# A change to a kernel

A Trainium2 kernel in raw Bass. Each change is traced through the code before it is run; then its result is given, and at the end why.

## The inputs

From the reference program:

~~~python
kernel_name = 'mk_decoder_postln_d1_seqx_r4_b64eb7'
~~~

The reference program's inputs, by name, type and shape:

~~~text
x: float32 [16, 256, 256]
ctx_1024: float32 [16, 256, 256]
L0_attn_w_qkv: float32 [768, 256]
L0_attn_w_out: float32 [256, 256]
L0_xattn_wq_w: float32 [256, 256]
L0_xattn_wq_b: float32 [256]
L0_xattn_wk_w: float32 [256, 256]
L0_xattn_wk_b: float32 [256]
L0_xattn_wv_w: float32 [256, 256]
L0_xattn_wv_b: float32 [256]
L0_ffn_router_prob: float32 [4, 512, 4]
L0_ffn_norm_w: float32 [256]
L0_ffn_norm_b: float32 [256]
L0_ffn_q_w: float32 [256, 256]
L0_ffn_q_b: float32 [256]
L0_ffn_k_w: float32 [256, 256]
L0_ffn_k_b: float32 [256]
L0_ffn_v_w: float32 [256, 256]
L0_ffn_v_b: float32 [256]
L0_ffn_o_w: float32 [256, 256]
L0_ffn_o_b: float32 [256]
~~~

## The kernel

This version passes the check below. Parts that the changes do not touch are left out, as marked.

~~~python
from contextlib import ExitStack
import concourse.bass as bass
from concourse import mybir
F32 = mybir.dt.float32
BF16 = mybir.dt.bfloat16
ALU = mybir.AluOpType
ACT = mybir.ActivationFunctionType
AX = mybir.AxisListType
NB, S, D = 16, 256, 256
P = 128
H1, D1 = 16, D // 16
H3, D3 = 8, D // 8
PREFIX = 16
EPS = 1e-5
NEG = -1.0e30
Q1_PARTS, K1_PARTS = (0, 0, 1, 1, 0, 2), (0, 1, 0, 1, 2, 0)
Q3_PARTS, K3_PARTS = ((0, 0, 1), (1, 0, 2)), ((0, 1, 0), (1, 2, 0))
MROW = 96
NESTED = ((128, 0, 0, 128), (64, 0, 128, 192), (32, 0, 192, 256), (128, 1, 0, 64))
NESTED_OUT = ((0, 128, 0, 0, 128), (0, 64, 0, 128, 256), (0, 64, 1, 0, 64), (64, 128, 1, 0, 32))
Q3_USED = (256, 192, 128, 128, 64, 64, 64, 64)
T3_BANKS = (((0, 0), (1, 256), (4, 448)), ((2, 0), (3, 128), (5, 256), (6, 320), (7, 384)))
T3_COLS = (512, 448)
LAG = {"P": 0, "A": 1, "B": 2, "C1": 2, "C": 3}
CONST_COLS = {}
# ... lines 26 to 30 left out
CONST_W = _at
def build(nc, xT, x, ctxT, consts, w1_qkvT, w1_oT, w2_qT, w2_kT, w2_vT, b2, bv2, w3_qT, w3_kT, w3_vT,
          w3_oT, b3, bv3, bo3, out):
    with ExitStack() as ctx:
        def sb(name, shape, dt=F32):
            return ctx.enter_context(nc.sbuf_tensor(name, shape, dt))
        def psum(name, shape):
            return ctx.enter_context(nc.psum_tensor(name, shape, F32))
        def sem(name):
            return ctx.enter_context(nc.semaphore(name))
        parts1_dram = nc.dram_tensor("parts1_dram", [6, D, S], BF16, kind="Internal").ap()
        parts3_dram = nc.dram_tensor("parts3_dram", [6, D, S], BF16, kind="Internal").ap()
        W1 = sb("W1", [P, 2, 3 * D])
        W1o = sb("W1o", [P, 2, D])
        W2q, W2k, W2v = sb("W2q", [P, 2, D]), sb("W2k", [P, 2, D]), sb("W2v", [P, 2, D])
# ... lines 46 to 51 left out
        CST = sb("CST", [P, CONST_W])
        ident = CST[:, CONST_COLS["ident"][0]:CONST_COLS["ident"][1]]
        identb = sb("identb", [P, P], BF16)
        MASKS = {"mask_q0": ("causal",) * 4, "mask_k0": ("bandT",) * 2}
# ... lines 56 to 61 left out
        XT = sb("XT", [P, 2, S])
        XR = sb("XR", [P, 2, D])
# ... lines 64 to 73 left out
        OT1 = sb("OT1", [P, 2, S])
        Y1, X1 = sb("Y1", [P, 2, D]), sb("X1", [P, 2, D])
        CT = sb("CT", [P, 2, S])
        X1T, Q2, K2 = sb("X1T", [P, 2, S]), sb("Q2", [P, 2, S]), sb("K2", [P, 2, S])
        V2 = sb("V2", [P, 2, D])
        nmax2, bias2 = sb("nmax2", [P, 2]), sb("bias2", [P, 2])
        sum2, rsum2 = sb("sum2", [P, 2]), sb("rsum2", [P, 2])
        P2, PT2 = sb("P2", [P, 3, P]), sb("PT2", [P, 3, P])
        Y2, X2, Z2 = sb("Y2", [P, 2, D]), sb("X2", [P, 2, D]), sb("Z2", [P, 2, D])
        XN = sb("XN", [P, 2, S])
        parts3 = sb("parts3", [P, 2, 3, 2, S], BF16)
        rest3 = sb("rest3", [P, 2, 2 * S])
# ... lines 86 to 93 left out
        Y3, OUT = sb("Y3", [P, 2, D]), sb("OUT", [P, 2, D])
# ... lines 95 to 106 left out
        xT_in, x_in, ctxT_in = sem("xT_in"), sem("x_in"), sem("ctxT_in")
        q_out1, k_out1, q_out3, k_out3 = (sem(n) for n in ("q_out1", "k_out1", "q_out3", "k_out3"))
        stacks1_in, stacks3_in = sem("stacks1_in"), sem("stacks3_in")
        out_stored = sem("out_stored")
        const_ready, pool_ready = sem("const_ready"), sem("pool_ready")
        proj1, scores1, mrows1, scoresT1, pv1, attn1 = (
            sem(n) for n in ("proj1", "scores1", "mrows1", "scoresT1", "pv1", "attn1"))
        proj2, attn2 = sem("proj2"), sem("attn2")
        proj3, scores3, mrows3, scoresT3, pv3, attn3 = (
            sem(n) for n in ("proj3", "scores3", "mrows3", "scoresT3", "pv3", "attn3"))
        high1, mid1, exp1 = sem("high1"), sem("mid1"), sem("exp1")
        act2, pT2 = sem("act2"), sem("pT2")
        v1_ready, xn_ready = sem("v1_ready"), sem("xn_ready")
        x1_ready, x2_ready, z2_ready, out_ready = (
            sem(n) for n in ("x1_ready", "x2_ready", "z2_ready", "out_ready"))
        high3, mid3, exp3 = sem("high3"), sem("mid3"), sem("exp3")
        low1, low3, y3_ready, select1 = sem("low1"), sem("low3"), sem("y3_ready"), sem("select1")
        rstd_ready = [sem(f"rstd_ready{i}") for i in range(4)]
        evac1, max1, msplit1, mcopy1, norm1, ln1 = (
            sem(n) for n in ("evac1", "max1", "msplit1", "mcopy1", "norm1", "ln1"))
        vev2, rec2, max2, ln2, ln2b = sem("vev2"), sem("rec2"), sem("max2"), sem("ln2"), sem("ln2b")
        evac3, max3, msplit3, mcopy3, norm3, ln3 = (
            sem(n) for n in ("evac3", "max3", "msplit3", "mcopy3", "norm3", "ln3"))
        N_EV1, N_EV3, N_ACT2, N_LN1, N_LN2, N_LN2B, N_LN3 = 2, 5, 7, 8, 8, 6, 10
        N_SC1, N_SC3, N_T1, N_T3 = 12, 5, 12, 4
        FILLS = {"A2_0": ("r0", "A", max1, N_SC1, N_SC1 - 1), "A2_1": ("r1", "A", max1, N_SC1, N_SC1),
                 "K2": ("m0", "B", act2, N_ACT2, 2), "X1T": ("m1", "B", act2, N_ACT2, 3),
                 "Q2": ("m0", "B", act2, N_ACT2, 5),
                 "C2_0": ("r0", "C", max3, N_SC3, N_SC3), "C2_1": ("r1", "C", max3, N_SC3, N_SC3 - 1),
                 "Pq": ("m1", "P", evac1, N_EV1, 1), "S2": ("m0", "B", act2, N_ACT2, 7),
                 "mT1": ("r0", "A", mcopy1, 2, 1), "Pk": ("r1", "P", evac1, N_EV1, 2),
                 "V2": ("m1", "B", vev2, 1, 1), "mT3": ("r0", "C", mcopy3, 2, 1),
                 "PT2": ("m0", "B", pT2, 1, 1), "Y2": ("r1", "B", ln2, N_LN2, 2),
                 "Pv": ("m1", "P", v1_ready, 2, 2), "C4": ("r0", "C", ln3, N_LN3, 4),
                 "Z": ("m0", "C1", xn_ready, 4, 4), "C1q": ("r1", "C1", evac3, N_EV3, 2),
                 "C1k": ("r0", "C1", evac3, N_EV3, 4), "A4": ("m0", "A", ln1, N_LN1, 2),
                 "C1v": ("m1", "C1", evac3, N_EV3, 5)}
        BANKS = {"m0": misc[:, 0, :], "m1": misc[:, 1, :], "r0": row_ps[:, 0, :], "r1": row_ps[:, 1, :]}
        def bank_of(fill):
            return BANKS[FILLS[fill][0]]
        def fixed(t):
            return type(t) is int
        def on(stage, t):
            return not fixed(t) or 0 <= t - LAG[stage] < NB
        def wait(eng, s, n):
            if not fixed(n) or n > 0:
                eng.wait_ge(s, n)
        def bank_free(pe, t, fill):
            order = list(FILLS)
            n = order.index(fill)
            same = [m for m in range(len(order)) if FILLS[order[m]][0] == FILLS[fill][0]]
            if not fixed(t):
                m = same[same.index(n) - 1]
                _, stage, s, per, after = FILLS[order[m]]
                pe.wait_ge(s, (t - LAG[stage] - (0 if m < n else 1)) * per + after)
                return
            for m in same:
                _, stage, s, per, after = FILLS[order[m]]
                seq = min(t - LAG[stage] - (0 if m < n else 1), NB - 1)
                if seq >= 0:
                    pe.wait_ge(s, seq * per + after)
        def steps(eng, run):
            for t in range(4):
                run(t, t % 2)
            with eng.Fori(4, NB - 1, 2) as t:
                run(t, 0)
                run(t + 1, 1)
            for t in range(NB, NB + LAG["C"]):
                run(t, t % 2)
        def wait_weights(eng, t):
            if fixed(t) and t == 1:
                eng.wait_ge(weights_in, 16 * 6)
            if fixed(t) and t == 2:
                eng.wait_ge(weights3_in, 16 * 10)
# ... lines 181 to 184 left out
            def load(dst, src, landed):
                sp.dma_start(dst, src).then_inc(landed, 16)
            def load_weights(pairs, landed):
                for dst, src in pairs:
                    load(dst[:], src.rearrange("(k p) o -> p k o", p=P), landed)
# ... lines 190 to 195 left out
            def load_weights3():
                load_weights(((W3q, w3_qT), (W3k, w3_kT), (W3v, w3_vT), (W3o, w3_oT)), weights3_in)
                load(B3[:], b3, weights3_in)
                load(B3v[:], bv3.partition_broadcast(P), weights3_in)
                sp.wait_ge(pool_ready, 8)
                for r0, r1, tile, f0, f1 in NESTED_OUT:
                    load(B3o[r0:r1, tile, f0:f1], bo3[f0:f1].partition_broadcast(r1 - r0), weights3_in)
            def run(t, odd):
                p, a, b, c1, c = (t - LAG[x] for x in ("P", "A", "B", "C1", "C"))
                def count(n):
                    return n if fixed(n) else sp.snap(n)
                def bounce_out(scratch, parts, i, wrote):
                    sp.dma_start(scratch[3 * i:3 * i + 3].rearrange("s (m p) t -> p s m t", p=P),
                                 parts[:, i, :, :, :]).then_inc(wrote, 16)
                def stack(dst, scratch, which, width, landed):
                    for r, part in enumerate(which):
                        sp.dma_start(dst[width * r:width * r + width, :, :], scratch[part].rearrange(
                            "(h d) t -> d h t", d=width)).then_inc(landed, 16)
# ... lines 214 to 250 left out
        def _(pool):
            for zeroed in (V1, XN, OT3, nmax3, nmaxp3, B3o):
                nc.gpsimd.memset(zeroed[:], 0.0).then_inc(pool_ready, 1)
            nc.gpsimd.memset(ones32[:], 1.0).then_inc(pool_ready, 1)
            nc.gpsimd.memset(minus_half[:], -0.5).then_inc(pool_ready, 1)
            pool.wait_ge(pool_ready, 8)
            def select(t, j):
                a = t - LAG["A"]
                g, f = j // 3, j % 3
                pool.wait_ge(exp1, N_T1 * a + j + 1)
                nc.gpsimd.tensor_tensor(pool_fence[:, j:j + 1], minus_half[:, 0:1], minus_half[:, 0:1], ALU.add)
                p = PT1[:, g % 2, f, :]
                if f < 2:
                    p = p.rearrange("p (u w q) -> p u w q", u=2, w=2)[:, :, 0, :]
                else:
                    p = p.rearrange("p (u q) -> p u q", u=4)
                nc.gpsimd.affine_select(p, p, [[0, 2 if f < 2 else 4], [1, P]], ALU.is_ge, fill_zero, base=0,
                                        channel_multiplier=-1).then_inc(select1, 1)
            fill_zero = pool.to_reg(0.0)
            def low_part(rest, parts, mid, low, i, n):
                pool.wait_ge(mid, n)
                nc.gpsimd.tensor_tensor(parts[:, i, 2, :, :].rearrange("p m t -> p (m t)"), rest[:, i, :],
                                        parts[:, i, 1, :, :].rearrange("p m t -> p (m t)"),
                                        ALU.subtract).then_inc(low, 1)
            def root(i, ready, n, seq):
                pool.wait_ge(ready, n)
                nc.gpsimd.tensor_tensor(rstd[:, i, :], vare[:, i, :], minus_half[:], ALU.pow)\
                    .then_inc(rstd_ready[i], 1)
                pool.wait_ge(rstd_ready[i], 2 * seq + 1)
                nc.gpsimd.tensor_tensor(shift[:, i, :], nmean[:, i, :], rstd[:, i, :], ALU.mult)\
                    .then_inc(rstd_ready[i], 1)
            def run(t, odd):
                wait_weights(pool, t)
                p, a, b, c1, c = (t - LAG[x] for x in ("P", "A", "B", "C1", "C"))
                if on("B", t):
                    root(0, ln1, N_LN1 * b + N_LN1, b)
                if on("P", t):
                    for i in range(2):
                        low_part(rest1, parts1, mid1, low1, i, 2 * p + i + 1)
                for j in range(N_T1):
                    if on("A", t):
                        select(t, j)
                    if on("B", t) and j == 1:
                        root(1, ln2, N_LN2 * b + N_LN2, b)
                    if on("B", t) and j == 5:
                        root(2, ln2b, N_LN2B * b + N_LN2B, b)
                    if on("C", t) and j == 8:
                        root(3, ln3, N_LN3 * c + N_LN3, c)
                if on("C1", t):
                    for i in range(2):
                        low_part(rest3, parts3, mid3, low3, i, 2 * c1 + i + 1)
                if on("C1", t):
                    pool.wait_ge(x2_ready, 2 * c1 + 2)
                    if on("C", t):
                        pool.wait_ge(out_ready, 2 * c + 2)
                    nc.gpsimd.tensor_tensor(Y3[:], X2[:], B3o[:], ALU.add).then_inc(y3_ready, 1)
                    pool.wait_ge(y3_ready, 2 * c1 + 1)
                    nc.gpsimd.tensor_tensor(Y3[:], Y3[:], X2[:], ALU.add).then_inc(y3_ready, 1)
            steps(pool, run)
        @block.scalar
        def _(act):
            def mid_part(rest, parts, evac, n, mid, i):
                act.wait_ge(evac, n)
                nc.scalar.activation(parts[:, i, 1, :, :].rearrange("p m t -> p (m t)"), rest[:, i, :],
                                     ACT.Copy).then_inc(mid, 1)
            def norm_end(i, y, dst, seq, ready):
                act.wait_ge(rstd_ready[i], 2 * seq + 2)
                for q in range(2):
                    nc.scalar.activation(dst[:, q, :], y[:, q, :], ACT.Identity, bias=shift[:, i, q:q + 1],
                                         scale=rstd[:, i, q:q + 1]).then_inc(ready, 1)
            def biased(dst, i, fill):
                for m in range(2):
                    nc.scalar.activation(dst[:, m, :], bank_of(fill)[:, m * S:m * S + S],
                                         ACT.Identity, bias=B2[:, i, m:m + 1]).then_inc(act2, 1)
            def high_part(t, i, fill):
                act.wait_ge(proj1, 3 * t + 1 + i)
                nc.scalar.activation(parts1[:, i, 0, :, :].rearrange("p m t -> p (m t)"), bank_of(fill),
                                     ACT.Copy).then_inc(high1, 1)
            def run(t, odd):
                wait_weights(act, t)
                b = t - LAG["B"]
                if on("P", t) and not (fixed(t) and t == 0):
                    act.wait_ge(proj1, 3 * t)
                    act.dma_start(XT[:], xT[:, :, bass.ds(t * S, S)]).then_inc(xT_in, 16)
                if on("B", t):
                    act.wait_ge(proj2, 5 * b + 1)
                    biased(K2, 1, "K2")
                    norm_end(0, Y1, X1, b, x1_ready)
                    act.wait_ge(proj2, 5 * b + 2)
                    nc.scalar.activation(X1T[:].rearrange("p m t -> p (m t)"), bank_of("X1T"),
                                         ACT.Copy).then_inc(act2, 1)
                    act.wait_ge(proj2, 5 * b + 3)
                    biased(Q2, 0, "Q2")
                if on("P", t):
                    high_part(t, 0, "Pq")
                    mid_part(rest1, parts1, evac1, N_EV1 * t + 1, mid1, 0)
                if on("B", t):
                    act.wait_ge(max2, 3 * b + 3)
                    for q, (lo, hi) in enumerate(((0, 128), (128, 384))):
                        nc.scalar.activation(P2[:].rearrange("p c k -> p (c k)")[:, lo:hi],
                                             bank_of("S2")[:, lo:hi], ACT.Exp,
                                             bias=bias2[:, q:q + 1], scale=1.0 / 16.0,
                                             accum_out=sum2[:, q:q + 1]).then_inc(act2, 1)
                if on("P", t):
                    high_part(t, 1, "Pk")
                    mid_part(rest1, parts1, evac1, N_EV1 * t + 2, mid1, 1)
                if on("B", t):
                    act.wait_ge(attn2, 2 * b + 1)
                    nc.scalar.activation(PT2[:].rearrange("p c k -> p (c k)"), bank_of("PT2")[:, 0:384],
                                         ACT.Copy).then_inc(pT2, 1)
                if on("C", t):
                    c = t - LAG["C"]
                    for j in range(N_T3):
                        act.wait_ge(scoresT3, N_T3 * c + j + 1)
                        n = T3_COLS[j % 2]
                        nc.scalar.activation(PT3[:, j // 2, j % 2, 0:n], col_ps[:, j % 2, 0:n], ACT.Exp,
                                             scale=1.0 / 16.0).then_inc(exp3, 1)
                a, c = t - LAG["A"], t - LAG["C"]
                for j in range(N_T1):
                    if on("A", t):
                        act.wait_ge(scoresT1, N_T1 * a + j + 1)
                        if j % 3 == 0:
                            wait(act, pv1, 4 * a - 1 + j // 3)
                        nc.scalar.activation(PT1[:, (j // 3) % 2, j % 3, :], col_ps[:, j % 2, :], ACT.Exp,
                                             scale=0.25).then_inc(exp1, 1)
                    if on("B", t) and j == 2:
                        norm_end(1, Y2, X2, b, x2_ready)
                    if on("B", t) and j == 7:
                        norm_end(2, X2, Z2, b, z2_ready)
                    if on("C", t) and j == 9:
                        wait(act, out_stored, 16 * c)
                        norm_end(3, Y3, OUT, c, out_ready)
                if on("C1", t):
                    c = t - LAG["C1"]
                    act.wait_ge(proj3, 4 * c + 1)
                    for rows, k, t0, t1 in NESTED:
                        nc.scalar.activation(XN[0:rows, k, t0:t1], bank_of("Z")[0:rows, k * S + t0:k * S + t1],
                                             ACT.Identity, bias=B3[0:rows, 1, k:k + 1],
                                             scale=B3[0:rows, 0, k:k + 1]).then_inc(xn_ready, 1)
                if on("P", t):
                    act.wait_ge(proj1, 3 * t + 3)
                    if on("A", t):
                        act.wait_ge(pv1, 4 * a + 4)
                    elif fixed(t) and t == 0:
                        act.wait_ge(pool_ready, 1)
                    v = bank_of("Pv").rearrange("p (kg w u d) -> p kg w u d", kg=4, w=2, u=4)
                    dst = V1[:].rearrange("p k (g w u) e -> p (k g) w u e", g=2, w=2)
                    for w in range(2):
                        nc.scalar.activation(dst[:, :, w, :, D1 * w:D1 * w + D1], v[:, :, w, :, :],
                                             ACT.Copy).then_inc(v1_ready, 1)
                if on("C1", t):
                    for i in range(2):
                        act.wait_ge(proj3, 4 * c + 2 + i)
                        for m in range(2):
                            nc.scalar.activation(parts3[:, i, 0, m, :], bank_of(("C1q", "C1k")[i])[:, m * S:m * S + S],
                                                 ACT.Identity, bias=B3[:, 2 + i, m:m + 1]).then_inc(high3, 1)
                        mid_part(rest3, parts3, evac3, N_EV3 * c + 2 + 2 * i, mid3, i)
            steps(act, run)
        @block.vector
        def _(dve):
            dve.wait_ge(consts_in, 16)
            cst = lambda n, lo=0, hi=P: CST[lo:hi, CONST_COLS[n][0]:CONST_COLS[n][1]]
            nc.vector.tensor_copy(identb[:], ident).then_inc(const_ready, 1)
# ... lines 414 to 421 left out
            def norm(i, y, s, base, n):
                for q in range(2):
                    nc.vector.bn_stats(stats[:, i, q, :], y[:, q, :]).then_inc(s, 1)
                dve.wait_ge(s, base + n + 2)
                nc.vector.memset(fence[:, N_SC1 + i:N_SC1 + i + 1], 0.0)
                for q in range(2):
                    nc.vector.bn_aggr(mv[:, i, q, :], stats[:, i, q, :]).then_inc(s, 1)
                dve.wait_ge(s, base + n + 4)
                nc.vector.tensor_scalar(vare[:, i, :], mv[:, i, :, 1], EPS, None, ALU.add).then_inc(s, 1)
                nc.vector.tensor_scalar(nmean[:, i, :], mv[:, i, :, 0], -1.0, None, ALU.mult).then_inc(s, 1)
            def split_max(nmax, nmaxp, heads, maxes, n_max, split, base):
                dve.wait_ge(maxes, n_max)
                nc.vector.tensor_copy(nmaxp[:, :, 0:heads], nmax[:]).then_inc(split, 1)
                dve.wait_ge(split, base + 1)
                nc.vector.tensor_tensor(nmaxp[:, :, heads:2 * heads], nmax[:], nmaxp[:, :, 0:heads],
                                        ALU.subtract).then_inc(split, 1)
            def copy_max(mrow, fill, ready, n, copied):
                dve.wait_ge(ready, n)
                nc.vector.tensor_copy(mrow[MROW:P, :], bank_of(fill)[MROW:P, :].bitcast(BF16)[:, 0:S])\
                    .then_inc(copied, 1)
            def spread_max(mrow, dst, heads, copied, n):
                dve.wait_ge(copied, n)
                nc.vector.tensor_copy(dst, mrow[MROW:P, :].unsqueeze(1).broadcast_to([32, heads, S]))\
                    .then_inc(copied, 1)
            def row_maxima(j, heads, dst, scores, n, done):
                dve.wait_ge(scores, n)
                nc.vector.tensor_reduce(dst, row_ps[:, j % 2, :].rearrange("p (h k) -> p h k", h=heads),
                                        AX.X, ALU.max, negate=True).then_inc(done, 1)
            def masked_maxima(j, nmax, scores, n):
                dve.wait_ge(scores, n)
                nc.vector.memset(fence[:, j:j + 1], 0.0)
                for u in range(2):
                    h = 2 * (j - 4) + u
                    last = nc.vector.tensor_tensor_reduce(
                        unused[:, h, :], row_ps[:, j % 2, u * S:u * S + S], mask_last[:], -1.0, 3.0e38,
                        ALU.add, ALU.min, nmax[:, 1, h:h + 1])
                last.then_inc(max1, 1)
            def rest1_of(t, i, fill):
                dve.wait_ge(high1, 2 * t + i + 1)
                nc.vector.tensor_tensor(rest1[:, i, :], bank_of(fill), parts1[:, i, 0, :, :].rearrange(
                    "p m t -> p (m t)"), ALU.subtract).then_inc(evac1, 1)
            def rest3_of(c1, i, fill):
                dve.wait_ge(high3, 4 * c1 + 2 * i + 2)
                for m in range(2):
                    nc.vector.scalar_tensor_tensor(
                        out=rest3[:, i, m * S:m * S + S], in0=bank_of(fill)[:, m * S:m * S + S],
                        scalar=B3[:, 2 + i, m:m + 1], in1=parts3[:, i, 0, m, :],
                        op0=ALU.add, op1=ALU.subtract).then_inc(evac3, 1)
            def add_row(dst, fill, row, done):
                nc.vector.tensor_tensor(dst[:], bank_of(fill).rearrange("p (m f) -> p m f", m=2),
                                        row[:].unsqueeze(1).broadcast_to([P, 2, D]), ALU.add).then_inc(done, 1)
            def divide1(a, half):
                dve.wait_ge(pv1, 4 * a + 2 * half + 2)
                nc.vector.reciprocal(rsum1[:, half, :], acc[:, half, 1, :]).then_inc(norm1, 1)
                dve.wait_ge(norm1, 4 * a + 2 * half + 1)
                nc.vector.tensor_tensor(OT1[:, half, :], acc[:, half, 0, :], rsum1[:, half, :],
                                        ALU.mult).then_inc(norm1, 1)
            def run(t, odd):
# ... lines 480 to 483 left out
                for j in range(N_SC1):
                    if on("A", t) and j < 4:
                        row_maxima(j, 4, nmax1[:, 0, 4 * j:4 * j + 4], scores1, N_SC1 * a + j + 1, max1)
                    elif on("A", t):
                        masked_maxima(j, nmax1, scores1, N_SC1 * a + j + 1)
                    if on("B", t) and j == 1:
                        dve.wait_ge(ln1, N_LN1 * b + 2)
                        norm(0, Y1, ln1, N_LN1 * b, 2)
                if on("A", t):
                    split_max(nmax1, nmaxp1, H1, max1, N_SC1 * a + N_SC1, msplit1, 2 * a)
                if on("C", t):
                    for j in range(N_SC3):
                        row_maxima(j, 2, nmax3[:, 0, 2 * j:2 * j + 2] if j < 4 else nmax3[:, 1, 0:2],
                                   scores3, N_SC3 * c + j + 1, max3)
                    split_max(nmax3, nmaxp3, H3, max3, N_SC3 * c + N_SC3, msplit3, 2 * c)
                if on("P", t):
                    rest1_of(t, 0, "Pq")
                if on("A", t):
                    copy_max(mrow1, "mT1", mrows1, a + 1, mcopy1)
                if on("B", t):
                    dve.wait_ge(proj2, 5 * b + 4)
                    for q, (lo, hi) in enumerate(((0, 128), (128, 384))):
                        nc.vector.tensor_reduce(nmax2[:, q:q + 1], bank_of("S2")[:, lo:hi], AX.X, ALU.max,
# ... lines 507 to 514 left out
                if on("B", t):
                    dve.wait_ge(proj2, 5 * b + 5)
                    add_row(V2, "V2", B2v, vev2)
                if on("A", t):
                    spread_max(mrow1, Q1[MROW:P, 1 - odd, :, :], H1, mcopy1, 2 * a + 1)
                if on("B", t):
                    dve.wait_ge(act2, N_ACT2 * b + 7)
                    nc.vector.reciprocal(rsum2[:], sum2[:]).then_inc(rec2, 1)
                    dve.wait_ge(rec2, b + 1)
# ... lines 524 to 526 left out
                        nc.vector.scalar_tensor_tensor(out=Y2[:, q, :], in0=bank_of("Y2")[:, q * D:q * D + D],
                                                       scalar=rsum2[:, q:q + 1], in1=X1[:, q, :],
                                                       op0=ALU.mult, op1=ALU.add).then_inc(ln2, 1)
# ... lines 530 to 542 left out
                if on("C", t):
                    dve.wait_ge(attn3, c + 1)
                    dve.wait_ge(y3_ready, 2 * c + 2)
                    for r0, r1, tile, f0, f1 in NESTED_OUT:
                        nc.vector.tensor_tensor(Y3[r0:r1, tile, f0:f1], bank_of("C4")[r0:r1, tile * D + f0:tile * D + f1],
                                                Y3[r0:r1, tile, f0:f1], ALU.add).then_inc(ln3, 1)
                    dve.wait_ge(ln3, N_LN3 * c + 4)
                    norm(3, Y3, ln3, N_LN3 * c, 4)
                if on("A", t):
# ... lines 552 to 558 left out
                if on("A", t):
                    dve.wait_ge(attn1, a + 1)
                    dve.wait_ge(x_in, 16 * a + 16)
                    for q in range(2):
                        nc.vector.tensor_tensor(Y1[:, q, :], bank_of("A4")[:, q * D:q * D + D], XR[:, q, :],
                                                ALU.add).then_inc(ln1, 1)
                if on("C1", t):
                    dve.wait_ge(proj3, 4 * c1 + 4)
                    add_row(V3, "C1v", B3v, evac3)
            steps(dve, run)
        @block.tensor
        def _(pe):
            mm = nc.tensor.matmul
            def tokens_by_feature(fill, w, xt, i, cols=S):
                m, k = i // 2, i % 2
                n = S if k == 0 else cols
                return mm(bank_of(fill)[:, m * S:m * S + n], w[:, k, m * P:m * P + P], xt[:, k, 0:n],
                          start=(k == 0), stop=(k == 1), skip_group_check=True)
            def features_by_token(fill, w, xt):
                for q in range(2):
                    for k in range(2):
                        last = mm(bank_of(fill)[:, q * D:q * D + D], xt[:, k, q * P:q * P + P], w[:, k, 0:D],
                                  start=(k == 0), stop=(k == 1))
                return last
            def turn(fill, src):
                for k in range(2):
                    for q in range(2):
                        last = nc.tensor.transpose(bank_of(fill)[:, k * S + q * P:k * S + q * P + P],
                                                   src[:, q, k * P:k * P + P], ident)
                return last
            def project(t, fill, ready, n, w, xt, i, done):
                if i == 0:
                    pe.wait_ge(ready, n)
                    bank_free(pe, t, fill)
                last = tokens_by_feature(fill, w, xt, i)
                if i == 3:
                    last.then_inc(done, 1)
            def Z(t):
                c = t - LAG["C1"]
                pe.wait_ge(z2_ready, 2 * c + 2)
                bank_free(pe, t, "Z")
                turn("Z", Z2).then_inc(proj3, 1)
            def C1_qk(t):
                c = t - LAG["C1"]
                pe.wait_ge(xn_ready, 4 * c + 4)
                for fill, w in (("C1q", W3q), ("C1k", W3k)):
                    bank_free(pe, t, fill)
                    for i in range(4):
                        last = tokens_by_feature(fill, w, XN, i, P)
                    last.then_inc(proj3, 1)
            def C1_v(t):
                bank_free(pe, t, "C1v")
                bank = bank_of("C1v")
                mm(bank[:, 0:D], XN[:, 0, 0:P], W3v[:, 0, :], start=True, stop=False)
                mm(bank[:, 0:D], XN[:, 1, 0:P], W3v[:, 1, :], start=False, stop=True)
                mm(bank[:, D:2 * D], XN[:, 0, P:S], W3v[:, 0, :], start=True, stop=True).then_inc(proj3, 1)
            def A2_scores(t, j, q1, k1):
                a = t - LAG["A"]
                bank = row_ps[:, j % 2, :]
                if j == 0:
                    pe.wait_ge(stacks1_in, 192 * a + 192)
                if j >= 2:
                    pe.wait_ge(max1, N_SC1 * a + j - 1)
                else:
                    bank_free(pe, t, ("A2_0", "A2_1")[j])
                if j < 4:
                    mm(bank, identb[:], masks["mask_q0"][:], start=True, stop=False)
                    for u in range(4):
                        h = 4 * j + u
                        last = mm(bank[:, u * P:u * P + P], q1[0:MROW, h, 0:P], k1[0:MROW, h, 0:P],
                                  start=False, stop=(u == 3))
                else:
                    for u in range(2):
                        h = 2 * (j - 4) + u
                        last = mm(bank[:, u * S:u * S + S], q1[0:MROW, h, P:S], k1[0:MROW, h, :],
                                  start=True, stop=True)
                last.then_inc(scores1, 1)
            def C2_scores(t, j):
                c = t - LAG["C"]
                if j == 0:
                    pe.wait_ge(stacks3_in, 192 * c + 192)
                if j >= 2:
                    pe.wait_ge(max3, N_SC3 * c + j - 1)
                else:
                    bank_free(pe, t, ("C2_0", "C2_1")[j])
                q, h0 = (0, 2 * j) if j < 4 else (1, 0)
                for u in range(2):
                    for s in range(2):
                        last = mm(row_ps[:, j % 2, u * S:u * S + S], Q3[0:MROW, s, h0 + u, q * P:q * P + P],
                                  K3[0:MROW, s, h0 + u, :], start=(s == 0), stop=(s == 1))
                last.then_inc(scores3, 1)
            def turn_max(t, stage, fill, split, nmaxp, ready):
                bank_free(pe, t, fill)
                pe.wait_ge(split, 2 * (t - LAG[stage]) + 2)
                rows = bank_of(fill)[MROW:P, :].bitcast(BF16)
                for q in range(2):
                    last = nc.tensor.transpose(rows[:, q * P:q * P + P], nmaxp[:, q, :], identb[:])
                last.then_inc(ready, 1)
            def turn_X1(t):
                pe.wait_ge(x1_ready, 2 * (t - LAG["B"]) + 2)
                bank_free(pe, t, "X1T")
                turn("X1T", X1).then_inc(proj2, 1)
            def S2(t):
                pe.wait_ge(act2, N_ACT2 * (t - LAG["B"]) + 5)
                bank_free(pe, t, "S2")
                bank = bank_of("S2")
                mm(bank[:, 0:P], identb[:], masks["mask_q0"][:, 0:P], start=True, stop=False)
                for k in range(2):
                    mm(bank[:, 0:P], Q2[:, k, 0:P], K2[:, k, 0:P], start=False, stop=(k == 1))
                mm(bank[:, S:S + P], identb[:], masks["mask_q0"][:, 0:P], start=True, stop=False,
                   skip_group_check=True)
                for k in range(2):
                    last = mm(bank[:, P:P + S], Q2[:, k, P:S], K2[:, k, :], start=False, stop=(k == 1),
                              skip_group_check=True)
                last.then_inc(proj2, 1)
            def V2_projection(t):
                bank_free(pe, t, "V2")
                features_by_token("V2", W2v, CT).then_inc(proj2, 1)
            def turn_P2(t):
                pe.wait_ge(act2, N_ACT2 * (t - LAG["B"]) + 7)
                bank_free(pe, t, "PT2")
                for i in range(3):
                    last = nc.tensor.transpose(bank_of("PT2")[:, i * P:i * P + P], P2[:, i, :], ident)
                last.then_inc(attn2, 1)
            def Y2_product(t):
                b = t - LAG["B"]
                pe.wait_ge(pT2, b + 1)
                pe.wait_ge(vev2, b + 1)
                bank_free(pe, t, "Y2")
                bank = bank_of("Y2")
                mm(bank[:, 0:D], PT2[:, 0, :], V2[:, 0, :], start=True, stop=True)
                mm(bank[:, D:2 * D], PT2[:, 1, :], V2[:, 0, :], start=True, stop=False)
                mm(bank[:, D:2 * D], PT2[:, 2, :], V2[:, 1, :], start=False, stop=True).then_inc(attn2, 1)
            def C3_scores(t, j):
                c = t - LAG["C"]
                if j == 0:
                    pe.wait_ge(mcopy3, 2 * c + 2)
                if j >= 2:
                    pe.wait_ge(exp3, N_T3 * c + j - 1)
                elif fixed(c):
                    pe.wait_ge(exp1, N_T1 * min(t - LAG["A"], NB))
                    wait(pe, exp3, N_T3 * c)
                else:
                    pe.wait_ge(exp1, N_T1 * (t - LAG["A"]))
# ... lines 703 to 755 left out
            def A3_products(t, g, f):
# ... lines 757 to 761 left out
                if g == 0 and f == 0:
                    pe.wait_ge(v1_ready, 2 * a + 2)
                    if not fixed(t) or t >= LAG["C"]:
                        pe.wait_ge(norm3, 8 * (t - LAG["C"] + 1))
                    if fixed(a):
                        wait(pe, norm1, 4 * a)
                if f < 2:
                    pe.wait_ge(select1, N_T1 * a + 3 * g + 2)
# ... lines 770 to 773 left out
                else:
                    pe.wait_ge(select1, N_T1 * a + 3 * g + 3)
                    for i in range(2):
                        for u in range(4):
                            w = V1[:, 1, 4 * g + u, :] if i == 0 else ones
                            last = mm(bank[32 * u:32 * u + 32, i, P:S], w, p[:, 2, u * P:u * P + P],
                                      start=False, stop=not even, skip_group_check=True)
                    last.then_inc(pv1, 1)
            def P_v(t):
                bank_free(pe, t, "Pv")
                features_by_token("Pv", W1[:, :, 2 * D:3 * D], XT).then_inc(proj1, 1)
            def A4(t):
                pe.wait_ge(norm1, 4 * (t - LAG["A"]) + 4)
                bank_free(pe, t, "A4")
                features_by_token("A4", W1o, OT1).then_inc(attn1, 1)
            def C4(t):
                pe.wait_ge(norm3, 8 * (t - LAG["C"]) + 8)
                bank_free(pe, t, "C4")
                bank = bank_of("C4")
                mm(bank[:, 0:D], OT3[:, 0, 0:P], W3o[:, 0, :], start=True, stop=False)
                mm(bank[:, 0:D], OT3[:, 1, 0:P], W3o[:, 1, :], start=False, stop=True)
                mm(bank[:, D:D + P], OT3[:, 0, P:S], W3o[:, 0, 0:P], start=True, stop=True).then_inc(attn3, 1)
            def run(t, odd):
                b = t - LAG["B"]
                wait_weights(pe, t)
                if fixed(t) and t == 1:
                    pe.wait_ge(const_ready, 10)
                    pe.wait_ge(pool_ready, 8)
                q1, k1 = Q1[:, 1 - odd], K1[:, 1 - odd]
                for j in range(N_SC1):
                    if on("A", t):
                        A2_scores(t, j, q1, k1)
                    if on("B", t):
                        if j < 4:
                            project(t, "K2", ctxT_in, 16 * b + 16, W2k, CT, j, proj2)
                        elif j == 6:
                            turn_X1(t)
                        elif j >= 8:
                            project(t, "Q2", act2, N_ACT2 * b + 3, W2q, X1T, j - 8, proj2)
                for j in range(N_SC3):
                    if on("C", t):
                        C2_scores(t, j)
                    if on("P", t) and j < 4:
                        project(t, "Pq", xT_in, 16 * t + 16, W1[:, :, 0:D], XT, j, proj1)
                if on("B", t):
                    S2(t)
                if on("A", t):
                    turn_max(t, "A", "mT1", msplit1, nmaxp1, mrows1)
                if on("P", t):
                    for i in range(4):
                        project(t, "Pk", xT_in, 16 * t + 16, W1[:, :, D:2 * D], XT, i, proj1)
                if on("C", t):
                    turn_max(t, "C", "mT3", msplit3, nmaxp3, mrows3)
                if on("B", t):
                    V2_projection(t)
                    turn_P2(t)
                for j in range(N_T3):
                    if on("C", t):
                        C3_scores(t, j)
                    if on("B", t) and j == 1:
                        Y2_product(t)
# ... lines 835 to 859 left out
    def put(name, a, rows=slice(None)):
        c[rows, CONST_COLS[name][0]:CONST_COLS[name][1]] = a
# ... lines 862 to 878 left out
def kernel(**inputs):
# ... lines 880 to 884 left out
    def by_feature(a):
        return a.reshape(NB * S, 2, P).transpose(2, 1, 0)
    def by_token(a):
        return a.reshape(NB * 2, P, D).transpose(1, 0, 2)
    def halves(*vs):
        return np.stack([v.reshape(2, P) for v in vs]).transpose(2, 0, 1)
# ... lines 891 to 903 left out
    args = [nc.dram_tensor(f"in_{k}", v.shape, mybir.dt.from_np(v.dtype), kind="ExternalInput").ap()
            for k, v in arrays.items()]
    out = nc.dram_tensor("out", (P, NB * 2, D), F32, kind="ExternalOutput").ap()
# ... lines 907 to 911 left out
~~~

## The check

Each version is built for the chip and then run in the instruction-level simulator with its race detector on. The run must end, and the outputs must be finite and agree with the reference within bounds. A version can fail by a data race, a semaphore race, a deadlock, NaN or inf, wrong values, a read of memory that it has not written, or a refusal by the build. The simulator fills memory that was never written with NaN and refuses most reads of bytes that still belong to an earlier tile.

## Change 1, to the kernel above

~~~diff
--- before.py
+++ after.py
@@ -130,17 +130,16 @@
         N_EV1, N_EV3, N_ACT2, N_LN1, N_LN2, N_LN2B, N_LN3 = 2, 5, 7, 8, 8, 6, 10
         N_SC1, N_SC3, N_T1, N_T3 = 12, 5, 12, 4
         FILLS = {"A2_0": ("r0", "A", max1, N_SC1, N_SC1 - 1), "A2_1": ("r1", "A", max1, N_SC1, N_SC1),
-                 "K2": ("m0", "B", act2, N_ACT2, 2), "X1T": ("m1", "B", act2, N_ACT2, 3),
-                 "Q2": ("m0", "B", act2, N_ACT2, 5),
+                 "K2": ("m0", "B", act2, N_ACT2, 2), "Pq": ("m1", "P", evac1, N_EV1, 1),
+                 "X1T": ("m0", "B", act2, N_ACT2, 3), "Q2": ("m1", "B", act2, N_ACT2, 5),
                  "C2_0": ("r0", "C", max3, N_SC3, N_SC3), "C2_1": ("r1", "C", max3, N_SC3, N_SC3 - 1),
-                 "Pq": ("m1", "P", evac1, N_EV1, 1), "S2": ("m0", "B", act2, N_ACT2, 7),
-                 "mT1": ("r0", "A", mcopy1, 2, 1), "Pk": ("r1", "P", evac1, N_EV1, 2),
-                 "V2": ("m1", "B", vev2, 1, 1), "mT3": ("r0", "C", mcopy3, 2, 1),
-                 "PT2": ("m0", "B", pT2, 1, 1), "Y2": ("r1", "B", ln2, N_LN2, 2),
-                 "Pv": ("m1", "P", v1_ready, 2, 2), "C4": ("r0", "C", ln3, N_LN3, 4),
-                 "Z": ("m0", "C1", xn_ready, 4, 4), "C1q": ("r1", "C1", evac3, N_EV3, 2),
-                 "C1k": ("r0", "C1", evac3, N_EV3, 4), "A4": ("m0", "A", ln1, N_LN1, 2),
-                 "C1v": ("m1", "C1", evac3, N_EV3, 5)}
+                 "Pk": ("m1", "P", evac1, N_EV1, 2), "S2": ("m0", "B", act2, N_ACT2, 7),
+                 "mT1": ("r0", "A", mcopy1, 2, 1), "V2": ("r1", "B", vev2, 1, 1),
+                 "mT3": ("r0", "C", mcopy3, 2, 1), "PT2": ("m0", "B", pT2, 1, 1),
+                 "Y2": ("m1", "B", ln2, N_LN2, 2), "Pv": ("r1", "P", v1_ready, 2, 2),
+                 "C4": ("r0", "C", ln3, N_LN3, 4), "Z": ("m0", "C1", xn_ready, 4, 4),
+                 "C1q": ("m1", "C1", evac3, N_EV3, 2), "C1k": ("r0", "C1", evac3, N_EV3, 4),
+                 "A4": ("m0", "A", ln1, N_LN1, 2), "C1v": ("m1", "C1", evac3, N_EV3, 5)}
         BANKS = {"m0": misc[:, 0, :], "m1": misc[:, 1, :], "r0": row_ps[:, 0, :], "r1": row_ps[:, 1, :]}
         def bank_of(fill):
             return BANKS[FILLS[fill][0]]
@@ -294,8 +293,8 @@
                         root(1, ln2, N_LN2 * b + N_LN2, b)
                     if on("B", t) and j == 5:
                         root(2, ln2b, N_LN2B * b + N_LN2B, b)
-                    if on("C", t) and j == 8:
-                        root(3, ln3, N_LN3 * c + N_LN3, c)
+                if on("C", t):
+                    root(3, ln3, N_LN3 * c + N_LN3, c)
                 if on("C1", t):
                     for i in range(2):
                         low_part(rest3, parts3, mid3, low3, i, 2 * c1 + i + 1)
@@ -336,14 +335,17 @@
                     act.wait_ge(proj2, 5 * b + 1)
                     biased(K2, 1, "K2")
                     norm_end(0, Y1, X1, b, x1_ready)
+                if on("P", t):
+                    high_part(t, 0, "Pq")
+                if on("B", t):
                     act.wait_ge(proj2, 5 * b + 2)
                     nc.scalar.activation(X1T[:].rearrange("p m t -> p (m t)"), bank_of("X1T"),
                                          ACT.Copy).then_inc(act2, 1)
                     act.wait_ge(proj2, 5 * b + 3)
                     biased(Q2, 0, "Q2")
                 if on("P", t):
-                    high_part(t, 0, "Pq")
                     mid_part(rest1, parts1, evac1, N_EV1 * t + 1, mid1, 0)
+                    high_part(t, 1, "Pk")
                 if on("B", t):
                     act.wait_ge(max2, 3 * b + 3)
                     for q, (lo, hi) in enumerate(((0, 128), (128, 384))):
@@ -352,7 +354,6 @@
                                              bias=bias2[:, q:q + 1], scale=1.0 / 16.0,
                                              accum_out=sum2[:, q:q + 1]).then_inc(act2, 1)
                 if on("P", t):
-                    high_part(t, 1, "Pk")
                     mid_part(rest1, parts1, evac1, N_EV1 * t + 2, mid1, 1)
                 if on("B", t):
                     act.wait_ge(attn2, 2 * b + 1)
@@ -377,16 +378,16 @@
                         norm_end(1, Y2, X2, b, x2_ready)
                     if on("B", t) and j == 7:
                         norm_end(2, X2, Z2, b, z2_ready)
-                    if on("C", t) and j == 9:
-                        wait(act, out_stored, 16 * c)
-                        norm_end(3, Y3, OUT, c, out_ready)
-                if on("C1", t):
-                    c = t - LAG["C1"]
-                    act.wait_ge(proj3, 4 * c + 1)
+                if on("C1", t):
+                    c1 = t - LAG["C1"]
+                    act.wait_ge(proj3, 4 * c1 + 1)
                     for rows, k, t0, t1 in NESTED:
                         nc.scalar.activation(XN[0:rows, k, t0:t1], bank_of("Z")[0:rows, k * S + t0:k * S + t1],
                                              ACT.Identity, bias=B3[0:rows, 1, k:k + 1],
                                              scale=B3[0:rows, 0, k:k + 1]).then_inc(xn_ready, 1)
+                if on("C", t):
+                    wait(act, out_stored, 16 * c)
+                    norm_end(3, Y3, OUT, c, out_ready)
                 if on("P", t):
                     act.wait_ge(proj1, 3 * t + 3)
                     if on("A", t):
@@ -400,11 +401,11 @@
                                              ACT.Copy).then_inc(v1_ready, 1)
                 if on("C1", t):
                     for i in range(2):
-                        act.wait_ge(proj3, 4 * c + 2 + i)
+                        act.wait_ge(proj3, 4 * c1 + 2 + i)
                         for m in range(2):
                             nc.scalar.activation(parts3[:, i, 0, m, :], bank_of(("C1q", "C1k")[i])[:, m * S:m * S + S],
                                                  ACT.Identity, bias=B3[:, 2 + i, m:m + 1]).then_inc(high3, 1)
-                        mid_part(rest3, parts3, evac3, N_EV3 * c + 2 + 2 * i, mid3, i)
+                        mid_part(rest3, parts3, evac3, N_EV3 * c1 + 2 + 2 * i, mid3, i)
             steps(act, run)
         @block.vector
         def _(dve):
@@ -489,6 +490,8 @@
                     if on("B", t) and j == 1:
                         dve.wait_ge(ln1, N_LN1 * b + 2)
                         norm(0, Y1, ln1, N_LN1 * b, 2)
+                    if on("P", t) and j == 9:
+                        rest1_of(t, 0, "Pq")
                 if on("A", t):
                     split_max(nmax1, nmaxp1, H1, max1, N_SC1 * a + N_SC1, msplit1, 2 * a)
                 if on("C", t):
@@ -496,8 +499,6 @@
                         row_maxima(j, 2, nmax3[:, 0, 2 * j:2 * j + 2] if j < 4 else nmax3[:, 1, 0:2],
                                    scores3, N_SC3 * c + j + 1, max3)
                     split_max(nmax3, nmaxp3, H3, max3, N_SC3 * c + N_SC3, msplit3, 2 * c)
-                if on("P", t):
-                    rest1_of(t, 0, "Pq")
                 if on("A", t):
                     copy_max(mrow1, "mT1", mrows1, a + 1, mcopy1)
                 if on("B", t):
@@ -574,11 +575,10 @@
                 n = S if k == 0 else cols
                 return mm(bank_of(fill)[:, m * S:m * S + n], w[:, k, m * P:m * P + P], xt[:, k, 0:n],
                           start=(k == 0), stop=(k == 1), skip_group_check=True)
-            def features_by_token(fill, w, xt):
-                for q in range(2):
-                    for k in range(2):
-                        last = mm(bank_of(fill)[:, q * D:q * D + D], xt[:, k, q * P:q * P + P], w[:, k, 0:D],
-                                  start=(k == 0), stop=(k == 1))
+            def features_by_token(fill, w, xt, q):
+                for k in range(2):
+                    last = mm(bank_of(fill)[:, q * D:q * D + D], xt[:, k, q * P:q * P + P], w[:, k, 0:D],
+                              start=(k == 0), stop=(k == 1))
                 return last
             def turn(fill, src):
                 for k in range(2):
@@ -671,9 +671,12 @@
                     last = mm(bank[:, P:P + S], Q2[:, k, P:S], K2[:, k, :], start=False, stop=(k == 1),
                               skip_group_check=True)
                 last.then_inc(proj2, 1)
-            def V2_projection(t):
-                bank_free(pe, t, "V2")
-                features_by_token("V2", W2v, CT).then_inc(proj2, 1)
+            def V2_projection(t, q):
+                if q == 0:
+                    bank_free(pe, t, "V2")
+                last = features_by_token("V2", W2v, CT, q)
+                if q == 1:
+                    last.then_inc(proj2, 1)
             def turn_P2(t):
                 pe.wait_ge(act2, N_ACT2 * (t - LAG["B"]) + 7)
                 bank_free(pe, t, "PT2")
@@ -781,11 +784,13 @@
                     last.then_inc(pv1, 1)
             def P_v(t):
                 bank_free(pe, t, "Pv")
-                features_by_token("Pv", W1[:, :, 2 * D:3 * D], XT).then_inc(proj1, 1)
+                features_by_token("Pv", W1[:, :, 2 * D:3 * D], XT, 0)
+                features_by_token("Pv", W1[:, :, 2 * D:3 * D], XT, 1).then_inc(proj1, 1)
             def A4(t):
                 pe.wait_ge(norm1, 4 * (t - LAG["A"]) + 4)
                 bank_free(pe, t, "A4")
-                features_by_token("A4", W1o, OT1).then_inc(attn1, 1)
+                features_by_token("A4", W1o, OT1, 0)
+                features_by_token("A4", W1o, OT1, 1).then_inc(attn1, 1)
             def C4(t):
                 pe.wait_ge(norm3, 8 * (t - LAG["C"]) + 8)
                 bank_free(pe, t, "C4")
@@ -803,10 +808,12 @@
                 for j in range(N_SC1):
                     if on("A", t):
                         A2_scores(t, j, q1, k1)
+                    if on("P", t) and 3 <= j < 7:
+                        project(t, "Pq", xT_in, 16 * t + 16, W1[:, :, 0:D], XT, j - 3, proj1)
                     if on("B", t):
-                        if j < 4:
-                            project(t, "K2", ctxT_in, 16 * b + 16, W2k, CT, j, proj2)
-                        elif j == 6:
+                        if 1 <= j < 5:
+                            project(t, "K2", ctxT_in, 16 * b + 16, W2k, CT, j - 1, proj2)
+                        elif j == 7:
                             turn_X1(t)
                         elif j >= 8:
                             project(t, "Q2", act2, N_ACT2 * b + 3, W2q, X1T, j - 8, proj2)
@@ -814,18 +821,17 @@
                     if on("C", t):
                         C2_scores(t, j)
                     if on("P", t) and j < 4:
-                        project(t, "Pq", xT_in, 16 * t + 16, W1[:, :, 0:D], XT, j, proj1)
+                        project(t, "Pk", xT_in, 16 * t + 16, W1[:, :, D:2 * D], XT, j, proj1)
                 if on("B", t):
                     S2(t)
                 if on("A", t):
                     turn_max(t, "A", "mT1", msplit1, nmaxp1, mrows1)
-                if on("P", t):
-                    for i in range(4):
-                        project(t, "Pk", xT_in, 16 * t + 16, W1[:, :, D:2 * D], XT, i, proj1)
+                if on("B", t):
+                    V2_projection(t, 0)
                 if on("C", t):
                     turn_max(t, "C", "mT3", msplit3, nmaxp3, mrows3)
                 if on("B", t):
-                    V2_projection(t)
+                    V2_projection(t, 1)
                     turn_P2(t)
                 for j in range(N_T3):
                     if on("C", t):
~~~

### Trace

**Step 1. The hunks.**
- FILLS: Pq moves ahead of X1T; X1T goes to m0, Q2 to m1, Pk to m1, V2 to r1, Y2 to m1, Pv to r1, C1q to m1. New chains: m0 = K2, X1T, S2, PT2, Z, A4; m1 = Pq, Q2, Pk, Y2, C1q, C1v; r0 = A2_0, C2_0, mT1, mT3, C4, C1k; r1 = A2_1, C2_1, V2, Pv.
- Pool: `root(3, ...)` leaves the j loop and follows it (ln3, rstd_ready[3]).
- ACT: `high_part(t, 0, "Pq")` moves before the X1T copy; `high_part(t, 1, "Pk")` moves before the S2 exponentials (parts1, high1).
- ACT: the last norm_end moves behind the XN writes; the name c1 replaces a reused c.
- DVE: `rest1_of(t, 0, "Pq")` moves into the N_SC1 loop at j == 9 (rest1, evac1).
- PE: features_by_token takes q; V2_projection is split by q; P_v and A4 call it twice.
- PE run: Pq moves into the A2 loop at j 3 to 6, K2 to j 1 to 4, turn_X1 to j 7, Q2 stays at j 8 to 11; Pk takes Pq's place beside the C2 scores; V2 straddles mT3.

**Step 2. Bank order against PE order.** Do the m1 and m0 chains match the issue order? PE issues K2 (starting at j=1), Pq (j=3), X1T (j=7), Q2 (j=8), then Pk, S2, V2, PT2, Y2. On m0 that is K2, X1T, S2, PT2; on m1 Pq, Q2, Pk, Y2. K2 and Pq interleave at j=3 and 4 but lie in different banks. The chains agree with the printed order; the positions of Pv, C4, Z, C1 and A4 calls are left out.

**Step 3. t=0.** Only "P" is on. Pq runs at j 3..6 after `xT_in` reaches 16; its bank_free finds no seq >= 0. The last matmul raises proj1 to 1. ACT's high_part waits `proj1, 3 * t + 1` = 1 and raises high1. With "A" off, the DVE loop waits for no scores, so at j=9 it meets high1 >= 1 and raises evac1 to 1. Pk's bank_free asks evac1 >= 1 through Pq and is released. This trip does not stall over Pq.

**Step 4. t=1: parts1 and rest1 reuse.** Pq now runs earlier, so may ACT overwrite parts1[:, 0, 0] while the t=0 bounce DMA still reads it? PE's A2_scores at j=0 waits `stacks1_in, 192 * a + 192` = 192 with a=0 before Pq starts at j=3. Those stacks read the scratch that the bounce fills, and the Trainium skill's DMA page says only the full semaphore count shows the data landed. The SP lines that tie the stack to the bounce are left out; the PE wait itself still precedes the Pq matmul. "B" is off, so Q2 does not exist here. PE continues through j=11, DVE reaches j=9 once scores1 is 10, and evac1 becomes 3, then 4 after Pk.

**Step 5. t=2, the first trip with "A", "B" and "P" all on.** Here a=1, b=0. Does Q2's new bank owner release in time? Q2 follows Pq in m1. At PE's j=8 the code runs first `A2_scores(t, 8, ...)`, which waits max1 >= 12+7 = 19 and raises scores1 to 12+9 = 21. Then comes `project(t, "Q2", act2, N_ACT2 * b + 3, W2q, X1T, j - 8, proj2)` with i=0, so `pe.wait_ge(ready, n)` (act2 >= 3) and `bank_free(pe, t, "Q2")` are issued.

The act2 part: ACT does biased K2 (2 increments), norm_end 0, high_part Pq (proj1 >= 7, raised by PE at j=6), then the X1T copy (proj2 >= 2, raised by PE at j=7). act2 reaches 3, so this wait can be met.

The bank_free part: t is fixed, so every m1 member is examined. For Pq, index 3 is below Q2's index 5, so seq = min(2 - 0 - 0, 15) = 2 and the wait is evac1 >= 2*2 + 1 = 5. Trips 0 and 1 gave 4. The fifth increment is rest1_of(2, 0).

**Step 6. When does DVE reach that rest1_of?** Its place is `if on("P", t) and j == 9:`, placed after the score branch of the same j. At j=9 DVE first runs masked_maxima(9), which begins with `dve.wait_ge(scores, n)` where n = 12*1 + 9 + 1 = 22. scores1 stands at 21. The 22nd increment is on the last matmul of A2_scores(9), issued by PE at j=9, behind the Q2 wait of j=8.

So PE waits for evac1 = 5, which DVE raises only after scores1 = 22; DVE waits for scores1 = 22, which PE raises only after evac1 = 5.

**Step 7. Can something else break the cycle?** Could evac1 come from elsewhere? The printed writer is rest1_of, N_EV1 = 2 per trip; its second call, for Pk, needs high1 = 6, hence Pk, which PE issues after the A2 loop. Could PE's queue pull A2_scores(9) ahead? The Trainium skill's tensor-engine page says the reorder window only pulls weight loads ahead; matmuls stay in program order. So scores1 cannot advance. Nothing in the cycle depends on timing.

**Step 8. The loop trips.** For t=4 bank_free waits on the predecessor only, Pq: evac1 >= 2t + 1, the same demand against scores1 = 12a + 10. The cycle would return each trip, though t=2 already stops there.

**Step 9. The other hunks, briefly.** c1 in ACT: c keeps its `t - LAG["C"]` value for norm_end 3 and c1 is defined under the same `on("C1", t)`, so the indices hold. The split V2 keeps one increment, at q == 1, and bank_free at q == 0; mT3 is in r0 while V2 is in r1, so the transposes that clear bits do so in another bank. Pool's root(3) now comes after all selects; ln3 needs attn3, and no printed select needs rstd_ready[3]. The left-out PE tail does not bear on t=2's j loop.

**Step 10. Weighing.** The cycle of steps 5 and 6 is certain on every schedule, at t=2, in the static prologue. No printed race or wrong-value hazard was found before it. The forecast is that the run stops with PE and DVE waiting on each other.

Verdict before the run: it deadlocks (chance of passing: 3 in 100).

### Result

The version deadlocked.

~~~text
DeadlockException: Deadlock detected!
simulate(): machine quiescent with 39 timeline(s) still parked — deadlock:
  core 0 I-1024: parked on SemWait { wait: SyncWait { sync_type: semaphore, id: 122, ant_name: Some("proj2"), wait_mode: sem_ge_imm, wait_value: Some(3), wait_reg: None }, receive_overhead_ns: 8 }
  core 0 I-115: parked on SemWait { wait: SyncWait { sync_type: semaphore, id: 144, ant_name: Some("low1"), wait_mode: sem_ge_imm, wait_value: Some(5), wait_reg: None }, receive_overhead_ns: 0 }
  core 0 I-1816: parked on SemWait { wait: SyncWait { sync_type: semaphore, id: 117, ant_name: Some("scores1"), wait_mode: sem_ge_imm, wait_value: Some(22), wait_reg: None }, receive_overhead_ns: 7 }
[cut]
~~~

## Trying a fix

Steps 5 and 6 found this fault. I-1816, parked on `scores1` for 22, is the vector wait of `masked_maxima(9)` in trip 2; the `rest1_of` behind it owes Q2's `bank_free` its fifth `evac1`. I-1024 (`proj2`, 3) and I-115 (`low1`, 5) wait downstream; the list is cut.

~~~diff
--- before.py
+++ after.py
@@ -491,5 +491,5 @@
                         dve.wait_ge(ln1, N_LN1 * b + 2)
                         norm(0, Y1, ln1, N_LN1 * b, 2)
-                    if on("P", t) and j == 9:
+                    if on("P", t) and j == 8:
                         rest1_of(t, 0, "Pq")
                 if on("A", t):
~~~

At j == 8 the vector engine needs only `scores1` = 12a + 9, which PE raises before Q2's waits, and `high1` = 2t + 1, which rests on Pq at PE's j = 6, K2 and the norm from j == 1. So `evac1` = 2t + 1 arrives while PE waits, and the counts stay the same. The risk is a second fault in the new bank chains or the moved ACT and Pool work, whose PE tail is partly left out. Chance of passing: 88 in 100.

The patched version passed the check.

The run confirms that `evac1` = 5 can arrive before `scores1` = 22, and that the new bank chains pass the simulator; the patched version was not run on a chip. The patch cures the fault and keeps every bank and move of the change, with `rest1_of` one turn earlier. `masked_maxima(9)` now stands behind the wait for `high1`. The printed code shows no second place to mend.

## Why change 1 failed

A bank's release must not sit behind a wait for PE work that is issued after the fill needing the bank. The rule comes from the code's waits. Before the change Q2 followed K2 in m0, whose release came from ACT, and Pq was issued after the score loop, where `rest1_of` also stood. The Trainium skill says PE pulls only weight loads ahead while matmuls stay in order, so a chip would hang too (not run).

The trace in hindsight. Steps 5 and 6 decided it, and they hold. Step 7's second `rest1_of` call sits on left-out lines; its need for `high1` = 6 follows from the printed function, and Pk's place after the score loop is printed. Step 4 leaves the SP tie between bounce and stack open, and step 2 leaves the PE tail open. The patched version keeps those parts of the change and passes, which settles them for the simulator only. Step 8's recurrence at t=4 was not run, since the failing version stopped at t=2.

To carry over. When PSUM banks are reassigned, or a fill or an evacuation is moved, check for each bank predecessor whether its release sits behind a wait for PE work issued after the fill that needs the bank.
